# A change to a kernel

A Trainium2 kernel in raw Bass. Each change is traced through the code before it is run; then its result is given, and at the end why.

## The inputs

From the reference program:

~~~python
kernel_name = 'mk_conv_seq_d1_conv_nchw64_c0af1e'
_drawn_inputs = setup_inputs
def setup_inputs(seed: int = 0):
    np.random.seed(seed)
    _w = jnp.asarray
    def _rec_inputs():
        import jax
        import jax.numpy as jnp
        _gk = jax.random.key(seed)
        x = -0.000125 + 0.9999 * jax.random.normal(jax.random.fold_in(_gk, 1), (2, 64, 512, 512), jnp.float32)
        return x
    x = _rec_inputs()
    def _L0_conv_setup():
        import jax, jax.numpy as jnp
        import numpy as np
        from jax import lax
        _REC_LO = np.array([0.23037781330885523, 0.7148465705525415, 0.6308807679295904, -0.02798376941698385, -0.18703481171888114, 0.030841381835986965, 0.032883011666982945, -0.010597401784997278], dtype=np.float32)
        _DEC_LO = _REC_LO[::-1].copy()
        _DEC_HI = (_REC_LO * np.array([-1.0, 1.0] * 4, dtype=np.float32)).copy()
        _FLEN = 8
        _K = 0.1
        _LN_EPS = 1e-05
        def _dwt_last(x):
            pad = [(0, 0)] * (x.ndim - 1) + [(_FLEN - 1, _FLEN - 1)]
            xe = jnp.pad(x, pad, mode='symmetric')[..., 1:]
            L = xe.shape[-1]
            lhs = xe.reshape(-1, 1, L)
            rhs = jnp.stack([jnp.asarray(_DEC_LO[::-1]), jnp.asarray(_DEC_HI[::-1])])[:, None, :]
            y = lax.conv_general_dilated(lhs, rhs, window_strides=(2,), padding='VALID')
            y = y.reshape(x.shape[:-1] + (2, y.shape[-1]))
            return (y[..., 0, :], y[..., 1, :])
        def _dwt_axis(x, axis):
            x = jnp.swapaxes(x, axis, -1)
            a, d = _dwt_last(x)
            return (jnp.swapaxes(a, axis, -1), jnp.swapaxes(d, axis, -1))
        key = jax.random.key(seed)
        k1, k2, k3 = jax.random.split(key, 3)
        B, C, H, W = (2, 64, 512, 512)
        x = jax.random.normal(k1, (B, C, H, W), dtype=jnp.float32)
        conv_w = jax.random.normal(k2, (C, C), dtype=jnp.float32) * (1.0 / np.sqrt(C))
        conv_b = jax.random.normal(k3, (C,), dtype=jnp.float32) * 0.01
        ln_w = jnp.ones((C,), dtype=jnp.float32)
        ln_b = jnp.zeros((C,), dtype=jnp.float32)
        return {'x': x, 'conv_w': conv_w, 'conv_b': conv_b, 'ln_w': ln_w, 'ln_b': ln_b}
    _L0_conv_all = _L0_conv_setup()
    _L0_conv_in = {k: v for k, v in _L0_conv_all.items() if k in ('conv_w', 'conv_b', 'ln_w', 'ln_b', )}
    del _L0_conv_all
    return {
        "x": x,
        "L0_conv_conv_w": _L0_conv_in["conv_w"],
        "L0_conv_conv_b": _L0_conv_in["conv_b"],
        "L0_conv_ln_w": _L0_conv_in["ln_w"],
        "L0_conv_ln_b": _L0_conv_in["ln_b"],
    }
def setup_inputs(seed=0):
    import zlib
    import numpy as np
    out = dict(_drawn_inputs(seed))
    spreads = {'L0_conv_ln_w': (1.0, 0.2), 'L0_conv_ln_b': (0.0, 0.1)}
    factors = {'L0_conv_conv_b': 5.937}
    for name, (base, spread) in spreads.items():
        noise = np.random.default_rng([zlib.crc32(name.encode()), seed]).standard_normal(out[name].shape)
        drawn = base * np.exp(spread * noise) if base else spread * noise
        out[name] = jnp.asarray(drawn.astype(out[name].dtype))
    for name, factor in factors.items():
        out[name] = (out[name] * factor).astype(out[name].dtype)
    return out
~~~

## The kernel

This version passes the check below. Parts that the changes do not touch are left out, as marked.

~~~python
from contextlib import ExitStack
import concourse.bass as bass
from concourse import mybir
import numpy as np
F32 = mybir.dt.float32
F32R = mybir.dt.float32r
ALU = mybir.AluOpType
ACT = mybir.ActivationFunctionType
AX = mybir.AxisListType
B, C, H, W = 2, 64, 512, 512
P = 128
NIMG = B * C
TAPS = 8
# ... lines 14 to 26 stand in the diff
PAIRS = L + 1
RG = 4
TPS = B * RG
STEPS = PAIRS // RG
TRIPS = STEPS // 2
# ... lines 32 to 38 stand in the diff
    lo = np.array([0.23037781330885523, 0.7148465705525415, 0.6308807679295904, -0.02798376941698385,
                   -0.18703481171888114, 0.030841381835986965, 0.032883011666982945,
                   -0.010597401784997278], dtype=np.float32)
    hi = (lo * np.array([-1.0, 1.0] * 4, dtype=np.float32))[::-1]
    full = np.zeros((2, L, H), np.float32)
    for f, taps in enumerate((lo, hi)):
        for n in range(L):
            for k in range(TAPS):
                i = 2 * n - (TAPS - 2) + k
                i = -1 - i if i < 0 else 2 * H - 1 - i if i >= H else i
                full[f, n, i] += taps[k]
# ... lines 50 to 56 stand in the diff
    f = s - i
    return i, (0.0 if i < 0 else 1.0 if i + 1 >= L else 1.0 - f), (1.0 if i < 0 else 0.0 if i + 1 >= L else f)
def column_upsampler():
    up = np.zeros((MB, W), np.float32)
    for (w0, n), low in zip(SEG, SEGLOW):
        for w in range(w0, w0 + n):
            i, a, b = lerp(w)
            for k, v in ((i, a), (i + 1, b)):
                if v:
                    up[k - low, w] = v
    return up
def first_row(pair):
    return (8097 * pair - 2000) // 4096
def row_weights():
    f = np.zeros((2, C, PAIRS, 2), np.float32)
    seen = np.zeros(H, int)
    for pair in range(PAIRS):
        for g in range(2):
            h = tile_row(pair) + g
            i, a, b = lerp(h)
            if i + 1 == pair:
                seen[h] += 1
                f[0, :, pair, g], f[1, :, pair, g] = -a, -b
    assert (seen == 1).all()
    return f.reshape(P, 2 * PAIRS)
def tile_row(pair):
    return 0 if pair == 0 else H - 2 if pair == PAIRS - 1 else first_row(pair)
def selectors():
    p = np.arange(P)
    mean = np.zeros((P, TPS // VB, P // VB), np.float32)
    spread = np.zeros((P, TPS, P), np.float32)
    for v in range(TPS // VB):
        for at in (0, LOW):
            mean[p, v, at + 2 * v + p // C] = 1.0 / C
    for t in range(TPS):
        for at in (0, LOW):
# ... lines 93 to 100 stand in the diff
    with ExitStack() as ctx:
        def sb(name, shape, dt=F32):
            return ctx.enter_context(nc.sbuf_tensor(name, shape, dt))
# ... lines 104 to 109 stand in the diff
        mean_sel = sb("mean_sel", [P, TPS // VB, P // VB])
        spread_sel = sb("spread_sel", [P, TPS, P], F32R)
        minus_low = sb("minus_low", [P, 1])
        gate_one = sb("gate_one", [P, 1])
        ln_eps = sb("ln_eps", [P, 1])
        zero_row = sb("zero_row", [P, L])
        w_t = sb("w_t", [P, C])
        w_sum = sb("w_sum", [P, 1])
        w_cent = sb("w_cent", [P, C])
        b_rows = sb("b_rows", [P, C])
        b_sum = sb("b_sum", [P, 1])
        b_col = sb("b_col", [P, 1])
        b_cent = sb("b_cent", [P, 1])
# ... lines 123 to 133 stand in the diff
        q_lo = sb("q_lo", [MB, 2, 3, P], F32R)
        y_sq = sb("y_sq", [P, 2 * VB, W])
        y = sb("y", [P, 2, TPS, W])
        z = sb("z", [P, 2, TPS, W])
        def part(tensor, rows, at, shape):
            dims = [chr(ord("a") + i) for i in range(len(tensor.shape) - 1)]
            flat = tensor[:].rearrange(f"p {' '.join(dims)} -> p ({' '.join(dims)})")
            n = int(np.prod(shape))
            to = [chr(ord("a") + i) for i in range(len(shape))]
            ap = flat[0:rows, at:at + n].rearrange(f"p ({' '.join(to)}) -> p {' '.join(to)}",
# ... lines 144 to 156 stand in the diff
        vr = sb("vr", [P, W])
        vrr = sb("vrr", [P, W])
        rstd = sb("rstd", [P, W])
        r_hi = sb("r_hi", [P, W], F32R)
# ... lines 161 to 166 stand in the diff
        dve_chain = sem("dve_chain")
# ... lines 168 to 181 stand in the diff
        resid_done = sem("resid_done")
        scaled_done = sem("scaled_done")
        m_done = sem("m_done")
# ... lines 185 to 204 left out
        norm_done = sem("norm_done")
        relu_done = [sem(f"relu_done{b}") for b in range(B)]
# ... lines 207 to 217 stand in the diff
            return banks[:, 2 + t % 4, :]
        v_bank = banks[:, 6, :]
        def z_tile(k):
            return z[:, k // TPS % 2, k % TPS, :]
        bc_bank = banks[:, 7, :]
        @block.sync
        def _(sp):
            def load_image(i, u):
# ... lines 226 to 231 stand in the diff
            sp.dma_start(w_t[:], bass.AP(conv_wt.tensor, 0, [[0, 2], [C, C], [1, C]])).then_inc(const_in, 16)
            for col, src in ((b_col, conv_b), (lnw_col, ln_w), (lnb_col, ln_b)):
                sp.dma_start(col[:], bass.AP(src.tensor, 0, [[0, 2], [1, C], [1, 1]])).then_inc(const_in, 16)
            sp.dma_start(b_rows[:], bass.AP(conv_b.tensor, 0, [[0, P], [1, C]])).then_inc(const_in, 16)
            sp.wait_ge(cleared, 1)
# ... lines 237 to 248 stand in the diff
                    load_image(2 * p + u, u)
                    if store:
                        store_m(p - M_LAG, u)
            for p in range(1, M_LAG):
                images(p, store=False)
            with sp.Fori(M_LAG, NIMG // 2) as p:
                images(p)
            def load_x(step, u, t):
                b, r = t // RG, t % RG
                pair = RG * step + r
                low = tile_row(pair) if isinstance(step, int) else first_row(pair)
                if not (isinstance(step, int) and step < 2):
                    sp.wait_ge(y_done, TPS * step - 2 * TPS + t + 1)
                sp.dma_start(x_rows[r % 2 * C:(r % 2 + 1) * C, u, b, r // 2],
                             x[b, :, bass.ds(low, 2), :]).then_inc(xr_landed[u][b], 16)
            def load_m(step, u, b):
                if not (isinstance(step, int) and step < 2):
                    sp.wait_ge(q_done, TPS * step - 2 * TPS + RG * b + RG)
                for s in range(2):
                    src = m_dram[b * C:(b + 1) * C, bass.ds(RG * step + s, RG), :]
                    sp.dma_start(m_rows[s * C:(s + 1) * C, u, b], src).then_inc(mr_landed[u][b], 16)
            for t in range(RG):
# ... lines 271 to 292 stand in the diff
                for t in range(TPS):
                    if t % RG == 0:
                        load_m(n, u, t // RG)
                    load_x(n, u, t)
            for n in range(2, 6):
                step(n, n % 2)
# ... lines 299 to 307 stand in the diff
            def store_row(g, b, step, r, u):
                pair = RG * step + r
                low = tile_row(pair) if isinstance(pair, int) else first_row(pair)
                t = RG * b + r % RG
                pool.dma_start(out[b, :, bass.ds(low + g, 1), :].rearrange("c h w -> c (h w)"),
                               z[g * C:(g + 1) * C, u if r >= 0 else 1 - u, t, :]
                               ).then_inc(z_stored[g][b][r % 2], 16)
            def store_z(step, u, j):
                b, r = j % B, j // B
                if not (isinstance(step, int) and step == 0 and r == 0):
# ... lines 318 to 322 left out
            def step(n, u):
                for j in range(TPS):
                    store_z(n, u, j)
            step(0, 0)
            step(1, 1)
            with pool.Fori(1, TRIPS) as p:
# ... lines 329 to 331 left out
            for b in range(B):
                for i in range(2):
                    pool.wait_ge(z_stored[0][b][i], 16 * ((PAIRS - i) // 2))
# ... lines 335 to 382 stand in the diff
                if r == 0:
# ... lines 384 to 386 left out
                if not (isinstance(p, int) and p == 0 and k < 2):
                    pe.wait_ge(q_copied, 2 * TPS * p + k - 1)
                for s in range(3):
                    last = nc.tensor.matmul(q_bank(k)[:, s, :], m_rows[:, u, b, r, SEGLOW[s]:SEGLOW[s] + MB],
                                            w_rows[:, u, 2 * r:2 * r + 2, :].rearrange("p g c -> p (g c)"),
                                            start=True, stop=True)
                last.then_inc(q_done, 1)
            def conv_x_ready(p, k):
# ... lines 395 to 397 left out
                if not (isinstance(p, int) and p == 0 and k < 4):
                    pe.wait_ge(y_copied, 2 * TPS * p + k - 2)
            def conv_x(k):
                u, b, r = k // TPS, k % TPS // RG, k % RG
                for g in range(2):
                    for t in range(2):
                        rows = slice(t * C, (t + 1) * C)
                        nc.tensor.matmul(y_bank(k + t)[g * C:(g + 1) * C, :], w_cent[rows, :],
                                         x_rows[rows, u, b, r // 2, g, :],
                                         start=True, stop=False, skip_group_check=True)
            def up(p, k):
                o = y_bank(k)
                pe.wait_ge(q_copied, 2 * TPS * p + k + 1)
                for s, (w0, n) in enumerate(SEG):
                    for part in (q_hi, q_lo):
                        last = nc.tensor.matmul(o[:, w0:w0 + n], part[:, k % 2, s, :], up_w[:, w0:w0 + n],
                                                start=False, stop=(s == 2 and part is q_lo), skip_group_check=True)
                last.then_inc(y_done, 1)
            def variances(p, k):
# ... lines 417 to 420 left out
                for t in range(VB):
                    rows = slice(P // VB * t, P // VB * (t + 1))
                    last = nc.tensor.matmul(v_bank[rows, :], mean_sel[:, v, :], y_sq[:, (k + t) % (2 * VB), :],
                                            start=(v == 0), stop=(v == TPS // VB - 1))
                last.then_inc(v_done, 1)
            def spread(p, k, first=False):
# ... lines 427 to 429 left out
                if not (first and k < 1):
# ... lines 431 to 433 left out
            def trip(p, first=False, last=False):
                tiles = TPS if last else 2 * TPS
                for k in range(tiles):
                    if k % VB == 2 and not (first and k == 2):
# ... lines 438 to 440 left out
                    if not (last and k == tiles - 1):
# ... lines 442 to 444 left out
                    if not (first and k < LAG):
# ... lines 446 to 454 stand in the diff
                trip(p)
            trip(TRIPS, last=True)
# ... lines 457 to 459 left out
        @block.scalar
# ... lines 461 to 519 stand in the diff
                    act.wait_ge(y_done, 2 * TPS * p + k - 1)
                nc.scalar.copy(q_hi[:, k % 2], q_bank(k)).then_inc(qhi_done, 1)
            def square_y(p, k):
                act.wait_ge(y_done, 2 * TPS * p + k + 1)
                if k % VB == 0 and not (isinstance(p, int) and p == 0 and k < 2 * VB):
                    act.wait_ge(v_done, 2 * TPS // VB * p + k // VB - 1)
                nc.scalar.activation(y_sq[:, k % (2 * VB), :], y_bank(k), ACT.Square, bias=b_cent[:]
                                     ).then_inc(ysq_done, 1)
                if not (isinstance(p, int) and p == 0):
                    act.wait_ge(norm_done, 2 * TPS * p + k - 2 * TPS + 1)
                nc.scalar.activation(y[:, k // TPS, k % TPS, :], y_bank(k), ACT.Identity, scale=lnw_col[:],
                                     bias=b_scaled[:]).then_inc(y_copied, 1)
            def first_rsqrt(n, u, first):
                act.wait_ge(v_done, TPS // VB * n + TPS // VB)
                if not first:
                    act.wait_ge(rstd_done, n)
                nc.scalar.activation(lvar[:], v_bank, ACT.Ln, bias=ln_eps[:]).then_inc(lvar_done, 1)
                act.wait_ge(lvar_done, n + 1)
                nc.scalar.activation(r_try[:], lvar[:], ACT.Exp, scale=-0.5).then_inc(rtry_done, 1)
            def trip(p, first=False, last=False):
                tiles = TPS if last else 2 * TPS
                for k in range(tiles):
                    if not (last and k == tiles - 1):
                        copy_q(p, k + 1)
                    if k % TPS == 2 and not (first and k == 2):
                        first_rsqrt(2 * p + k // TPS - 1, 1 - k // TPS, first)
                    if k >= 1:
                        square_y(p, k - 1)
                    elif not first:
# ... lines 549 to 551 left out
            trip(0, first=True)
            with act.Fori(1, TRIPS) as p:
                trip(p)
            trip(TRIPS, last=True)
# ... lines 556 to 558 left out
        def _(dve):
# ... lines 560 to 585 stand in the diff
                    dve.wait_ge(rec_done, n)
                    nc.vector.scalar_tensor_tensor(resid[:], energy, GATE_ONE, rec[:, u],
# ... lines 588 to 621 stand in the diff
            nc.vector.reduce_sum(w_sum[:], w_t[:], AX.X)
            nc.vector.reduce_sum(b_sum[:], b_rows[:], AX.X).then_inc(dve_chain, 1)
            dve.wait_ge(dve_chain, 1)
            nc.vector.scalar_tensor_tensor(w_cent[:], w_sum[:].to_broadcast([P, C]), -1.0 / C, w_t[:],
                                           ALU.mult, ALU.add)
            nc.vector.scalar_tensor_tensor(b_cent[:], b_sum[:], -1.0 / C, b_col[:], ALU.mult, ALU.add
                                           ).then_inc(dve_chain, 1)
            dve.wait_ge(dve_chain, 2)
# ... lines 630 to 648 stand in the diff
                f = rows_f[:, bass.ds((2 * p + u) * WCOLS, WCOLS)]
                nc.vector.tensor_tensor(w_rows[:, u], f.unsqueeze(2).to_broadcast([P, WCOLS, C]),
                                        w_cent[:].unsqueeze(1).to_broadcast([P, WCOLS, C]),
                                        ALU.mult).then_inc(wr_done, 1)
            def relu(p, k):
                dve.wait_ge(norm_done, 2 * TPS * p + k + 1)
                zt = z_tile(k)
                nc.vector.tensor_scalar(zt, zt, lnb_col[:], 0.0, ALU.add, ALU.max
                                        ).then_inc(relu_done[k % TPS // RG], 16)
            def split_q(p, k):
                dve.wait_ge(qhi_done, 2 * TPS * p + k + 1)
                if not (isinstance(p, int) and p == 0 and k < 2):
# ... lines 661 to 663 left out
            def read_variance(n, u, first):
                dve.wait_ge(lvar_done, n + 1)
                if not first:
                    dve.wait_ge(vr_done, n)
                nc.vector.tensor_scalar(var[:], v_bank, LN_EPS, None, ALU.add).then_inc(var_done, 1)
            def newton(n, part):
                if part == 0:
                    dve.wait_ge(rtry_done, n + 1)
                    dve.wait_ge(var_done, n + 1)
                    nc.vector.tensor_tensor(vr[:], var[:], r_try[:], ALU.mult).then_inc(vr_done, 1)
                if part == 1:
                    dve.wait_ge(vr_done, n + 1)
                    nc.vector.scalar_tensor_tensor(vrr[:], vr[:], -0.5, r_try[:],
                                                   ALU.mult, ALU.mult).then_inc(vrr_done, 1)
                if part == 2:
                    dve.wait_ge(vrr_done, n + 1)
                    nc.vector.scalar_tensor_tensor(rstd[:], vrr[:], 1.5, r_try[:],
                                                   ALU.add, ALU.mult).then_inc(rstd_done, 1)
            def split_r(n, u, part):
# ... lines 683 to 687 left out
                if part == 1:
# ... lines 689 to 691 left out
                    nc.vector.scalar_tensor_tensor(r_parts[:, u, :], r_hi[:].bitcast(F32), minus_low[:], rstd[:],
                                                   ALU.mult, ALU.add).then_inc(r_done, 1)
            def normalise(p, k):
# ... lines 695 to 702 left out
                nc.vector.tensor_tensor(z_tile(k), bc_bank, y[:, k2 // TPS, k2 % TPS, :], ALU.mult).then_inc(norm_done, 1)
            def trip(p, first=False, last=False):
                tiles = TPS if last else 2 * TPS
                for k in range(tiles):
                    u, at = k // TPS, k % TPS
# ... lines 708 to 734 left out
            trip(0, first=True)
            trip(1)
            with dve.Fori(2, TRIPS) as p:
                trip(p)
            trip(TRIPS, last=True)
            read_variance(STEPS - 1, 0, False)
            for part in range(3):
                newton(STEPS - 1, part)
            for part in range(2):
                split_r(STEPS - 1, 0, part)
# ... lines 745 to 748 left out
_OUTS = [((B, C, H, W), 'float32')]
def kernel(**inputs):
# ... lines 751 to 755 left out
    arrays, args = {}, []
# ... lines 757 to 763 stand in the diff
        arrays[f"in_{name}_dram"] = a
# ... lines 765 to 768 left out
    build(nc, *args)
# ... lines 770 to 772 left out
~~~

## The check

Each version is built for the chip and then run in the instruction-level simulator with its race detector on. The run must end, and the outputs must be finite and agree with the reference within bounds. A version can fail by a data race, a semaphore race, a deadlock, NaN or inf, wrong values, a read of memory that it has not written, or a refusal by the build. The simulator fills memory that was never written with NaN and refuses most reads of bytes that still belong to an earlier tile.

## Change 1, to the kernel above

~~~diff
--- before.py
+++ after.py
@@ -14,13 +14,21 @@
 L = (H + TAPS - 1) // 2
 NB = H // P
 BW = P // 2 + 3
+HB = 64
+QW = HB // 2 + 3
 HALF = P + 3
-LAP = 2 * HALF - L
+MAIN = 2 * P
+TAIL = L - MAIN
+TIMG = 16
+TROWS = 6
+TP = TROWS * TIMG
+TGROUP = 64
+NTAIL = NIMG // TGROUP
+LAGS = 9
 K_GATE = 0.1
 LN_EPS = 1e-5
 GATE_ONE = 1.0 + 1e-8 / K_GATE ** 2
 MB = 88
-MSTART = [0, MB, 2 * HALF - MB]
 MPAD = L + 2
 SEG = [(0, 172), (172, 170), (342, 170)]
 SEGLOW = [0, 86, L - MB]
@@ -32,7 +40,7 @@
 WCOLS = 2 * RG
 VB = 4
 LOW = P // VB // 2
-M_LAG = 3
+M_LAG = 2
 Z_LAG = 5
 LAG = TPS + 6
 def filter_bands():
@@ -50,7 +58,11 @@
     bands = np.zeros((P, NB, 2, BW), np.float32)
     for q in range(NB):
         bands[:, q] = full[:, q * BW - 3 * q:q * BW - 3 * q + BW, q * P:(q + 1) * P].transpose(2, 0, 1)
-    return bands
+    sums = np.stack((bands, bands * np.array([1.0, -1.0], np.float32)[:, None]), axis=3)
+    tail = np.zeros((TROWS, TIMG, 2, TAIL, TIMG), np.float32)
+    for i in range(TIMG):
+        tail[:, i, :, :, i] = full[:, MAIN:, H - TROWS:].transpose(2, 0, 1)
+    return bands, sums, tail.reshape(TP, 2 * TAIL * TIMG)
 def lerp(n):
     s = (n + 0.5) * L / H - 0.5
     i = int(np.floor(s))
@@ -93,8 +105,9 @@
             spread[at + P // VB * (t % VB) + 2 * (t // VB) + p // C, t, p] = 1.0
     minus_low = -(p % (P // VB) >= LOW).astype(np.float32)[:, None]
     return mean, spread, minus_low
-def build(nc, x, conv_wt, conv_b, ln_w, ln_b, c_bands, c_up, c_rows, c_mean, c_spread, c_low, out):
+def build(nc, x, conv_wt, conv_b, ln_w, ln_b, c_bands, c_sums, c_tail, c_up, c_rows, c_mean, c_spread, c_low, out):
     m_dram = nc.dram_tensor("m_scratch", (NIMG, MPAD, L), F32, kind="Internal").ap()
+    x_tail = x.rearrange("b (k j i) h w -> i (b k j) h w", i=TIMG, j=TGROUP // TIMG)
     x_img = x.rearrange("b c (q p) w -> (b c) p q w", p=P)
     x_rows_of = x.rearrange("b c h w -> b h c w")
     out_rows_of = out.rearrange("b c h w -> b h c w")
@@ -104,6 +117,8 @@
         def sem(name):
             return ctx.enter_context(nc.semaphore(name))
         bands = sb("bands", [P, NB, 2, BW])
+        sums = sb("sums", [P, NB, 2, 2, BW])
+        tail_band = sb("tail_band", [TP, 2 * TAIL * TIMG])
         up_in = sb("up_in", [MB, W])
         up_w = sb("up_w", [MB, W], F32R)
         rows_f = sb("rows_f", [P, 2 * PAIRS])
@@ -123,11 +138,11 @@
         b_scaled = sb("b_scaled", [P, 1])
         lnw_col = sb("lnw_col", [P, 1])
         lnb_col = sb("lnb_col", [P, 1])
-        rec = sb("rec", [MB, 2, 3, L])
-        resid = sb("resid", [MB, 3, L])
-        scaled = sb("scaled", [MB, 3, L])
+        rec = sb("rec", [P, 2, 4, HALF])
+        resid = sb("resid", [P, 4, HALF])
+        scaled = sb("scaled", [P, 2, 2, HALF])
         x_rows = sb("x_rows", [P, 2, B, RG // 2, 2, W])
-        m_out = sb("m_out", [MB, 2, 3, L])
+        m_out = sb("m_out", [P, 2, 2, L])
         m_rows = sb("m_rows", [P, 2, B, RG, L])
         w_rows = sb("w_rows", [P, 2, WCOLS, C])
         q_hi = sb("q_hi", [MB, 2, 3, P], F32R)
@@ -144,13 +159,13 @@
                                                    **dict(zip(to[:-1], shape[:-1])))
             return ap, at + n
         x_in, _ = part(y, P, 0, (2, NB, W))
-        hfilt, _ = part(x_rows, P, 2 * TPS * W - 2 * NB * 2 * 2 * HALF, (2, NB, 2, 2 * HALF))
+        hfilt, _ = part(x_rows, P, 2 * TPS * W - 2 * NB * 2 * MAIN, (2, NB, 2, MAIN))
         spread_in, _ = part(x_rows, P, 0, (TPS, P))
-        sq, _ = part(y_sq, MB, 0, (3, 2, L))
-        uv, at = part(z, MB, 0, (2, 3, 2, L))
-        det, at = part(z, MB, at, (2, 3, L))
-        energy, at = part(z, MB, at, (3, L))
-        logd, _ = part(z, MB, at, (3, L))
+        sq, _ = part(y_sq, P, 0, (2, 2, 2, HALF))
+        sd, at = part(z, P, 0, (2, 2, 2, 2, HALF))
+        energy, at = part(z, P, at, (4, HALF))
+        logd, at = part(z, P, at, (4, HALF))
+        x_last, _ = part(z, TP, at, (NIMG // TIMG, W))
         var = sb("var", [P, W])
         lvar = sb("lvar", [P, W])
         r_try = sb("r_try", [P, W])
@@ -161,6 +176,7 @@
         r_parts = sb("r_parts", [P, 2, W], F32R)
         banks = ctx.enter_context(nc.psum_tensor("banks", [P, 8, 512], F32))
         bands_in = sem("bands_in")
+        sums_in = sem("sums_in")
         const_in = sem("const_in")
         cleared = sem("cleared")
         pads_out = sem("pads_out")
@@ -168,14 +184,17 @@
         ready = sem("ready")
         x_landed = [sem(f"x_landed{i}") for i in range(2)]
         m_stored = [sem(f"m_stored{i}") for i in range(2)]
+        tail_in = sem("tail_in")
+        tail_stored = sem("tail_stored")
+        first_done = sem("first_done")
+        upper_done = [sem(f"upper_done{j}") for j in range(4)]
+        unit_open = sem("unit_open")
         h_done = sem("h_done")
-        h_act = sem("h_act")
-        h_dve = sem("h_dve")
+        h_copied = [sem(f"h_copied{q}") for q in range(NB)]
+        w_done = sem("w_done")
+        sd_done = [sem(f"sd_done{k}") for k in range(2)]
         folded = sem("folded")
-        w_done = sem("w_done")
-        uv_done = sem("uv_done")
         sq_done = sem("sq_done")
-        det_done = sem("det_done")
         energy_done = sem("energy_done")
         log_done = sem("log_done")
         rec_done = sem("rec_done")
@@ -207,11 +226,12 @@
         NCONST = 10
         WREADY = 1
         block = ctx.enter_context(nc.Block())
-        def h_bank(col_block):
-            pair = banks[:, 2 * (col_block % 2):2 * (col_block % 2) + 2, 0:2 * HALF]
-            return pair.rearrange("p h (f n) -> p h f n", f=2)
-        def w_bank(row_block):
-            return banks[0:MB, 4 + 2 * (row_block % 2):6 + 2 * (row_block % 2), 0:L]
+        def h_bank(q):
+            return banks[:, q, :].rearrange("p (f n) -> p f n", f=2)
+        def w_bank(v):
+            return banks[:, 4 + v, 0:2 * HALF].rearrange("p (s n) -> p s n", s=2)
+        def w_banks(blk):
+            return banks[:, 4 + 2 * blk:6 + 2 * blk, 0:2 * HALF].rearrange("p h (s n) -> p h s n", s=2)
         def q_bank(t):
             return banks[0:MB, t % 2, 0:3 * P].rearrange("p (s m) -> p s m", s=3)
         def y_bank(t):
@@ -226,6 +246,7 @@
                 sp.dma_start(x_in[:, u], x_img[i]).then_inc(x_landed[u], 16)
             sp.dma_start(bands[:], c_bands).then_inc(bands_in, 16)
             load_image(0, 0)
+            sp.dma_start(sums[:], c_sums).then_inc(sums_in, 16)
             for dst, src in ((up_in[:], c_up), (rows_f[:], c_rows),
                              (mean_sel[:], c_mean), (spread_in, c_spread), (minus_low[:], c_low)):
                 sp.dma_start(dst, src).then_inc(const_in, 16)
@@ -237,12 +258,13 @@
             sp.dma_start(m_dram[:, 0, :], zero_row[:]).then_inc(pads_out, 16)
             sp.dma_start(m_dram[:, MPAD - 1, :], zero_row[:]).then_inc(pads_out, 16)
             load_image(1, 1)
+            sp.dma_start(tail_band[:], c_tail).then_inc(tail_in, 16)
+            for r in range(TROWS):
+                sp.dma_start(x_last[r * TIMG:(r + 1) * TIMG], x_tail[:, :, H - TROWS + r, :]).then_inc(tail_in, 16)
             def store_m(i2, u):
-                sp.wait_ge(m_done, 2 * i2 + u + 1)
-                for k, at, rows, n in ((0, 0, MB, 0), (1, 0, P - MB, MB),
-                                       (1, HALF - MB, L - MB - P, P), (2, 0, MB, L - MB)):
-                    sp.dma_start(m_dram[2 * i2 + u, 1 + n:1 + n + rows, :],
-                                 m_out[at:at + rows, u, k, :]).then_inc(m_stored[u], 16)
+                sp.wait_ge(m_done, 4 * i2 + 2 * u + 2)
+                sp.dma_start(m_dram[2 * i2 + u, 1:1 + MAIN, :].rearrange("(k p) n -> p k n", p=P),
+                             m_out[:, u]).then_inc(m_stored[u], 16)
             def images(p, store=True):
                 for u in range(2):
                     sp.wait_ge(h_done, 8 * p + NB * u - NB)
@@ -271,22 +293,21 @@
                 load_x(0, 0, t)
             sp.wait_ge(pads_out, 32)
             for u in range(2):
-                sp.wait_ge(m_stored[u], 4 * 16 * (C // 2))
+                sp.wait_ge(m_stored[u], 16 * (C // 2))
             for u in range(2):
                 load_m(u, u, 0)
             for i2 in range(NIMG // 2 - M_LAG, NIMG // 2 - 1):
                 for u in range(2):
                     store_m(i2, u)
-            sp.wait_ge(w_done, 3 * (NIMG - 1))
             for t in range(RG, TPS):
                 load_x(0, 0, t)
-            sp.wait_ge(w_done, 3 * NIMG)
+            sp.wait_ge(w_done, 4 * (NIMG + NTAIL))
             for t in range(TPS):
                 load_x(1, 1, t)
             for u in range(2):
                 store_m(NIMG // 2 - 1, u)
             for u in range(2):
-                sp.wait_ge(m_stored[u], 4 * 16 * (NIMG // 2))
+                sp.wait_ge(m_stored[u], 16 * (NIMG // 2))
             for u in range(2):
                 load_m(u, u, 1)
             def step(n, u):
@@ -299,9 +320,17 @@
             with sp.Fori(3, TRIPS) as p:
                 for u in range(2):
                     step(2 * p + u, u)
+            sp.wait_ge(tail_stored, 16 * TAIL * 2 * NTAIL)
             step(STEPS - 1, 0)
         @block.gpsimd
         def _(pool):
+            for i in range(NTAIL):
+                pool.wait_ge(m_done, 2 * (NIMG + i + 1))
+                for blk in range(2):
+                    img = TGROUP * i + 2 * TIMG * blk
+                    for n in range(TAIL):
+                        pool.dma_start(m_dram[img:img + 2 * TIMG, 1 + MAIN + n, :],
+                                       m_out[2 * TIMG * n:2 * TIMG * (n + 1), i % 2, blk, :]).then_inc(tail_stored, 16)
             def stored_before(g, b, step, r):
                 if not (isinstance(step, int) and RG * step + r < 0):
                     pool.wait_ge(z_stored[g][b][r % 2], 16 * (RG // 2) * step + 16 * (r // 2) + 16)
@@ -335,48 +364,114 @@
                     pool.wait_ge(z_stored[1][b][i], 16 * (PAIRS // 2))
         @block.tensor
         def _(pe):
-            def h_filters(i2, u, first=False):
-                pe.wait_ge(x_landed[u], 16 * i2 + 16)
+            def h_ready(i2, u, q):
+                if q == 0:
+                    pe.wait_ge(x_landed[u], 16 * i2 + 16)
+                if not (isinstance(i2, int) and 2 * i2 + u == 0):
+                    for c in (q, q + 1):
+                        pe.wait_ge(h_copied[c], 2 * i2 + u)
+            def w_ready(i2, u, blk):
+                if not (isinstance(i2, int) and 2 * i2 + u == 0):
+                    pe.wait_ge(sd_done[blk], 2 * i2 + u)
+            def h_part(u, r, q, k):
+                rows, at = slice(HB * r, HB * r + HB), HB // 2 * r
+                n = min(QW, MAIN - HB * k - at)
+                for c in range(2):
+                    last = nc.tensor.matmul(h_bank(q)[HB * c:HB * c + HB, :, HB * k + at:HB * k + at + n],
+                                            x_in[rows, u, k, P * q + HB * c:P * q + HB * c + HB],
+                                            bands[rows, k, :, at:at + n], start=(r == 0 and k == 0),
+                                            stop=(r == 1 and k == NB - 1), skip_group_check=True)
+                return last
+            def w_part(u, r, v, k):
+                rows, at = slice(HB * r, HB * r + HB), HB // 2 * r
+                blk, q, f = v // 2, 2 * (v % 2) + k // 2, k % 2
+                for c in range(2):
+                    last = nc.tensor.matmul(w_bank(v)[HB * c:HB * c + HB, :, HB * (k // 2) + at:HB * (k // 2) + at + QW],
+                                            hfilt[rows, u, q, 1 - f, P * blk + HB * c:P * blk + HB * c + HB],
+                                            sums[rows, q, f, :, at:at + QW], start=(r == 0 and k == 0),
+                                            stop=(r == 1 and k == 3), skip_group_check=True)
+                return last
+            def upper(i2, u, n):
+                n2, v, unit, k = i2 + u, 1 - u, n // 4, n % 4
+                if n % 8 == 0:
+                    if unit < NB:
+                        h_ready(n2, v, unit)
+                    else:
+                        w_ready(i2, u, unit // 2 - 2)
+                    pe.sem_inc(unit_open, 1)
+                last = h_part(v, 0, unit, k) if unit < NB else w_part(u, 0, unit - NB, k)
+                if n % 8 == 7:
+                    last.then_inc(first_done if isinstance(i2, int) and i2 < 0 else upper_done[n // 8], 1)
+            def lower(i2, u, n):
+                v, unit, k = 1 - u, n // 4, n % 4
+                if n % 8 == 0:
+                    if isinstance(i2, int) and i2 < 0:
+                        pe.wait_ge(first_done, n // 8 + 1)
+                    elif isinstance(i2, int) and i2 == NIMG // 2 - 1 and u == 1:
+                        pe.wait_ge(upper_done[n // 8], NIMG)
+                    else:
+                        pe.wait_ge(upper_done[n // 8], 2 * i2 + u + 1)
+                    pe.sem_inc(unit_open, 1)
+                last = h_part(v, 1, unit, k) if unit < NB else w_part(u, 1, unit - NB, k)
+                if k == 3:
+                    last.then_inc(h_done if unit < NB else w_done, 1)
+            def step(i2, u, after=True):
+                for n in range(8 * NB):
+                    if after or n >= 4 * NB:
+                        upper(i2, u, n)
+                    if n < LAGS:
+                        lower(i2 - 1 + u, 1 - u, 8 * NB - LAGS + n)
+                    elif after or n >= 4 * NB + LAGS:
+                        lower(i2, u, n - LAGS)
+            pe.wait_ge(bands_in, 16)
+            for n in range(4 * NB):
+                upper(-1, 1, n)
+                if n >= LAGS:
+                    lower(-1, 1, n - LAGS)
+            pe.wait_ge(sums_in, 16)
+            for n in range(8 * NB):
+                upper(0, 0, n)
+                if n < LAGS:
+                    lower(-1, 1, 4 * NB - LAGS + n)
+                else:
+                    lower(0, 0, n - LAGS)
+            step(0, 1)
+            with pe.Fori(1, NIMG // 2 - 1) as p:
+                step(p, 0)
+                step(p, 1)
+            step(NIMG // 2 - 1, 0)
+            step(NIMG // 2 - 1, 1, after=False)
+            for n in range(LAGS):
+                lower(NIMG // 2 - 1, 1, 8 * NB - LAGS + n)
+            def h_tail(i):
                 for q in range(NB):
-                    if not (first and q < 2):
-                        done = 8 * i2 + NB * u + q - 1
-                        pe.wait_ge(h_act, done)
-                        pe.wait_ge(h_dve, done)
-                    o = h_bank(q)
-                    for k in range(NB):
-                        n = 64 * (k % 2)
-                        last = nc.tensor.matmul(o[:, k // 2, :, n:n + BW], x_in[:, u, k, q * P:(q + 1) * P],
-                                                bands[:, k], start=(k % 2 == 0), stop=(k % 2 == 1),
-                                                skip_group_check=True)
+                    pe.wait_ge(h_copied[q], NIMG + i)
+                    for j in range(TGROUP // TIMG):
+                        o = banks[:, q, 0:TGROUP // TIMG * TP].rearrange("p (f k n j i) -> p f k n j i", f=2, k=2, n=TAIL, j=2)
+                        last = nc.tensor.matmul(o[:, :, j // 2, :, j % 2],
+                                                x_last[:, TGROUP // TIMG * i + j, P * q:P * q + P],
+                                                tail_band[:].rearrange("p (f n i) -> p f n i", f=2, n=TAIL),
+                                                start=True, stop=True)
                     last.then_inc(h_done, 1)
-            def w_filters(i2, u, first=False):
-                pe.wait_ge(folded, 2 * i2 + u + 1)
-                for k in range(3):
-                    if not (first and k < 2):
-                        done = 6 * i2 + 3 * u + k - 1
-                        pe.wait_ge(uv_done, done)
-                    o = w_bank(3 * u + k)
-                    for f in range(2):
-                        for q in range(NB):
-                            last = nc.tensor.matmul(o[:, f, 64 * q:64 * q + BW],
-                                                    hfilt[:, u, q, 1 - f, MSTART[k]:MSTART[k] + MB],
-                                                    bands[:, q, f, :], start=(q == 0), stop=(q == NB - 1),
-                                                    skip_group_check=True)
+            def w_tail(i):
+                parts = hfilt[:, i % 2].rearrange("p q f n -> p q (f n)")[:, :, 0:TGROUP // TIMG * TP].rearrange(
+                    "p q (f k m) -> p q f k m", f=2, k=2)
+                for copied in h_copied:
+                    pe.wait_ge(copied, NIMG + i + 1)
+                for v in range(4):
+                    if v % 2 == 0:
+                        pe.wait_ge(sd_done[v // 2], NIMG + i)
+                    for k in range(4):
+                        blk, q, f = v // 2, 2 * (v % 2) + k // 2, k % 2
+                        last = nc.tensor.matmul(w_bank(v)[0:TP, :, HB * (k // 2):HB * (k // 2) + BW],
+                                                parts[:, q, 1 - f, blk], sums[:, q, f],
+                                                start=(k == 0), stop=(k == 3), skip_group_check=True)
                     last.then_inc(w_done, 1)
-            pe.wait_ge(bands_in, 16)
-            h_filters(0, 0, first=True)
-            h_filters(0, 1)
-            w_filters(0, 0, first=True)
-            h_filters(1, 0)
-            w_filters(0, 1)
-            with pe.Fori(1, NIMG // 2 - 1) as p:
-                h_filters(p, 1)
-                w_filters(p, 0)
-                h_filters(p + 1, 0)
-                w_filters(p, 1)
-            h_filters(NIMG // 2 - 1, 1)
-            w_filters(NIMG // 2 - 1, 0)
-            w_filters(NIMG // 2 - 1, 1)
+            pe.wait_ge(tail_in, 16 * (TROWS + 1))
+            for i in range(NTAIL):
+                h_tail(i)
+            for i in range(NTAIL):
+                w_tail(i)
             def conv_m(p, k):
                 p, k = p + k // (2 * TPS), k % (2 * TPS)
                 u, b, r = k // TPS, k % TPS // RG, k % RG
@@ -446,9 +541,8 @@
                         spread(p, k - LAG, first)
                     up(p, k)
             pe.wait_ge(ready, WREADY)
-            for bank_user in (h_act, h_dve):
-                pe.wait_ge(bank_user, NB * NIMG)
-            pe.wait_ge(uv_done, 3 * NIMG)
+            for bank_user in (*h_copied, *sd_done):
+                pe.wait_ge(bank_user, NIMG + NTAIL)
             conv_m(0, 0)
             trip(0, first=True)
             with pe.Fori(1, TRIPS) as p:
@@ -461,59 +555,69 @@
         def _(act):
             nc.scalar.preload_act_table_set("natural_log_exp_and_others")
             act.wait_ge(cleared, 1)
-            def copy_h(i2, u, q):
+            def copy_h(i2, u, q, n=2 * MAIN):
                 act.wait_ge(h_done, 8 * i2 + NB * u + q + 1)
-                if q == 0 and not (isinstance(i2, int) and i2 == 0):
-                    act.wait_ge(w_done, 6 * i2 + 3 * u - 3)
-                nc.scalar.copy(hfilt[:, u, q, :, 0:HALF], h_bank(q)[:, 0]).then_inc(h_act, 1)
-            def copy_uv(i2, u, k):
-                act.wait_ge(w_done, 6 * i2 + 3 * u + k + 1)
-                if k == 0 and not (isinstance(i2, int) and i2 == 0):
-                    act.wait_ge(det_done, 2 * i2 + u - 1)
-                    act.wait_ge(sq_done, 2 * i2 + u - 1)
-                nc.scalar.copy(uv[:, u, k], w_bank(3 * u + k)).then_inc(uv_done, 1)
+                if q == 1 and not (isinstance(i2, int) and i2 == 0):
+                    act.wait_ge(w_done, 8 * i2 + 4 * u - 4)
+                nc.scalar.copy(hfilt[:, u, q].rearrange("p f n -> p (f n)")[:, 0:n], banks[:, q, 0:n]).then_inc(h_copied[q], 1)
+            def copy_sd(i2, u, blk):
+                act.wait_ge(w_done, 8 * i2 + 4 * u + 2 * blk + 2)
+                if blk == 0 and not (isinstance(i2, int) and i2 == 0):
+                    act.wait_ge(scaled_done, 2 * i2 + u - 1)
+                nc.scalar.copy(sd[:, u, blk].rearrange("p h s n -> p h (s n)"),
+                               banks[:, 4 + 2 * blk:6 + 2 * blk, 0:2 * HALF]).then_inc(sd_done[blk], 1)
             def squares(i2, u):
-                act.wait_ge(uv_done, 6 * i2 + 3 * u + 3)
-                if not (isinstance(i2, int) and i2 == 0 and u == 0):
+                act.wait_ge(folded, 2 * i2 + u + 1)
+                if not (isinstance(i2, int) and 2 * i2 + u == 0):
                     act.wait_ge(energy_done, 2 * i2 + u)
-                nc.scalar.activation(sq, uv[:, u], ACT.Square, scale=1.0 / K_GATE).then_inc(sq_done, 1)
+                nc.scalar.activation(sq, sd[:, u], ACT.Square, scale=0.5 ** 0.5 / K_GATE).then_inc(sq_done, 1)
             def log(i2, u):
                 act.wait_ge(energy_done, 2 * i2 + u + 1)
-                if not (isinstance(i2, int) and i2 == 0 and u == 0):
+                if not (isinstance(i2, int) and 2 * i2 + u == 0):
                     act.wait_ge(rec_done, 2 * i2 + u)
-                nc.scalar.activation(logd, energy, ACT.Ln, bias=gate_one[0:MB, :]).then_inc(log_done, 1)
+                nc.scalar.activation(logd, energy, ACT.Ln, bias=gate_one[:]).then_inc(log_done, 1)
             def exp(i2, u):
                 act.wait_ge(log_done, 2 * i2 + u + 1)
                 if not (isinstance(i2, int) and i2 == 0):
-                    act.wait_ge(m_done, 2 * i2 + u - 1)
+                    act.wait_ge(m_done, 4 * i2 + 2 * u - 2)
                 nc.scalar.activation(rec[:, u], logd, ACT.Exp, scale=-1.0).then_inc(rec_done, 1)
             def step(i2, u, before=True, after=True):
                 n2, b2, v = i2 + u, i2 - 1 + u, 1 - u
-                for q in range(NB):
-                    if after:
-                        copy_h(n2, v, q)
-                    if before and q == 1:
-                        squares(b2, v)
-                for k in range(3):
-                    copy_uv(i2, u, k)
-                    if before and k == 0:
-                        log(b2, v)
-                    if before and k == 1:
-                        exp(b2, v)
-            for q in range(NB):
+                if before:
+                    copy_sd(b2, v, 1)
+                if after:
+                    copy_h(n2, v, 1)
+                if before:
+                    squares(b2, v)
+                if after:
+                    copy_h(n2, v, 3)
+                if before:
+                    log(b2, v)
+                copy_sd(i2, u, 0)
+                if before:
+                    exp(b2, v)
+            for q in (1, 3):
                 copy_h(0, 0, q)
             step(0, 0, before=False)
             step(0, 1)
-            step(1, 0)
-            step(1, 1)
-            with act.Fori(2, NIMG // 2 - 1) as p:
+            with act.Fori(1, NIMG // 2 - 1) as p:
                 step(p, 0)
                 step(p, 1)
             step(NIMG // 2 - 1, 0)
             step(NIMG // 2 - 1, 1, after=False)
+            copy_sd(NIMG // 2 - 1, 1, 1)
+            for i in range(NTAIL):
+                for q in (1, 3):
+                    copy_h(NIMG // 2, i, q, TGROUP // TIMG * TP)
             squares(NIMG // 2 - 1, 1)
             log(NIMG // 2 - 1, 1)
             exp(NIMG // 2 - 1, 1)
+            for i in range(NTAIL):
+                for blk in range(2):
+                    copy_sd(NIMG // 2, i, blk)
+                squares(NIMG // 2, i)
+                log(NIMG // 2, i)
+                exp(NIMG // 2, i)
             def copy_q(p, k):
                 act.wait_ge(q_done, 2 * TPS * p + k + 1)
                 if not (isinstance(p, int) and p == 0 and k < 2):
@@ -560,26 +664,23 @@
             nc.vector.memset(gate_one[:], GATE_ONE)
             nc.vector.memset(ln_eps[:], LN_EPS)
             nc.vector.memset(zero_row[:], 0.0).then_inc(cleared, 1)
-            def copy_h(i2, u, q):
+            def copy_h(i2, u, q, n=2 * MAIN):
                 dve.wait_ge(h_done, 8 * i2 + NB * u + q + 1)
                 if q == 0 and not (isinstance(i2, int) and i2 == 0):
-                    dve.wait_ge(w_done, 6 * i2 + 3 * u - 3)
-                nc.vector.tensor_copy(hfilt[:, u, q, :, HALF:2 * HALF], h_bank(q)[:, 1]).then_inc(h_dve, 1)
+                    dve.wait_ge(w_done, 8 * i2 + 4 * u - 4)
+                nc.vector.tensor_copy(hfilt[:, u, q].rearrange("p f n -> p (f n)")[:, 0:n], banks[:, q, 0:n]
+                                      ).then_inc(h_copied[q], 1)
             def fold(i2, u):
-                dve.wait_ge(h_act, 8 * i2 + NB * u + NB)
-                dve.wait_ge(h_dve, 8 * i2 + NB * u + NB)
-                both = hfilt[:, u, :, :, HALF:HALF + LAP]
-                nc.vector.tensor_tensor(both, both, hfilt[:, u, :, :, HALF - LAP:HALF], ALU.add).then_inc(folded, 1)
-            def detail(i2, u):
-                dve.wait_ge(uv_done, 6 * i2 + 3 * u + 3)
-                if not (isinstance(i2, int) and i2 == 0):
-                    dve.wait_ge(scaled_done, 2 * i2 + u - 1)
-                nc.vector.tensor_tensor(det[:, u], uv[:, u, :, 0, :], uv[:, u, :, 1, :], ALU.add).then_inc(det_done, 1)
+                for done in sd_done:
+                    dve.wait_ge(done, 2 * i2 + u + 1)
+                nc.vector.tensor_tensor(sd[:, u, :, 1, :, 0:HALF - P], sd[:, u, :, 0, :, P:HALF],
+                                        sd[:, u, :, 1, :, 0:HALF - P], ALU.add).then_inc(folded, 1)
             def energies(i2, u):
                 dve.wait_ge(sq_done, 2 * i2 + u + 1)
-                if not (isinstance(i2, int) and i2 == 0 and u == 0):
+                if not (isinstance(i2, int) and 2 * i2 + u == 0):
                     dve.wait_ge(resid_done, 2 * i2 + u)
-                nc.vector.tensor_tensor(energy, sq[:, :, 0, :], sq[:, :, 1, :], ALU.add).then_inc(energy_done, 1)
+                parts = sq.rearrange("p k h s n -> p (k h) s n")
+                nc.vector.tensor_tensor(energy, parts[:, :, 0], parts[:, :, 1], ALU.add).then_inc(energy_done, 1)
             def gate(i2, u, part):
                 n = 2 * i2 + u + 1
                 if part == 0:
@@ -588,34 +689,38 @@
                                                    ALU.add, ALU.mult).then_inc(resid_done, 1)
                 if part == 1:
                     dve.wait_ge(resid_done, n)
-                    dve.wait_ge(det_done, n)
-                    nc.vector.scalar_tensor_tensor(scaled[:], resid[:], -2.0, det[:, u],
+                    nc.vector.scalar_tensor_tensor(scaled[:].rearrange("p k h n -> p (k h) n"), resid[:], -2.0,
+                                                   sd[:, u].rearrange("p k h s n -> p (k h) s n")[:, :, 0],
                                                    ALU.add, ALU.mult).then_inc(scaled_done, 1)
                 if part == 2:
                     dve.wait_ge(scaled_done, n)
-                    if not (isinstance(i2, int) and i2 == 0):
-                        dve.wait_ge(m_stored[u], 4 * 16 * i2)
-                    nc.vector.tensor_tensor(m_out[:, u], scaled[:], rec[:, u], ALU.mult).then_inc(m_done, 1)
+                    if isinstance(i2, int) and i2 >= NIMG // 2:
+                        dve.wait_ge(m_stored[u], 16 * (NIMG // 2))
+                    elif not (isinstance(i2, int) and i2 == 0):
+                        dve.wait_ge(m_stored[u], 16 * i2)
+                    r = rec[:, u].rearrange("p (k h) n -> p k h n", k=2)
+                    nc.vector.tensor_tensor(m_out[:, u, :, 0:P], scaled[:, :, 0, 0:P], r[:, :, 0, 0:P], ALU.mult
+                                            ).then_inc(m_done, 1)
+                    nc.vector.tensor_tensor(m_out[:, u, :, P:L], scaled[:, :, 1], r[:, :, 1], ALU.mult
+                                            ).then_inc(m_done, 1)
             def step(i2, u, before=True, after=True):
                 n2, b2, v = i2 + u, i2 - 1 + u, 1 - u
-                two_before = not (isinstance(i2, int) and i2 == 0)
-                for q in range(NB):
-                    if after:
-                        copy_h(n2, v, q)
-                    if two_before and q == 1:
-                        gate(i2 - 1, u, 0)
-                    if before and q == 2:
-                        energies(b2, v)
+                two_before = not (isinstance(i2, int) and 2 * i2 + u < 2)
+                if before:
+                    fold(b2, v)
+                if two_before:
+                    gate(i2 - 1, u, 0)
+                    gate(i2 - 1, u, 1)
                 if after:
-                    fold(n2, v)
+                    copy_h(n2, v, 0)
+                if two_before:
+                    gate(i2 - 1, u, 2)
+                if after:
+                    copy_h(n2, v, 2)
                 if before:
-                    detail(b2, v)
-                if two_before:
-                    gate(i2 - 1, u, 1)
-                    gate(i2 - 1, u, 2)
-            for q in range(NB):
+                    energies(b2, v)
+            for q in (0, 2):
                 copy_h(0, 0, q)
-            fold(0, 0)
             dve.wait_ge(const_in, 16 * NCONST)
             nc.vector.tensor_copy(spread_sel[:], spread_in)
             nc.vector.tensor_copy(up_w[:], up_in[:])
@@ -630,19 +735,25 @@
             nc.vector.tensor_tensor(b_scaled[:], b_cent[:], lnw_col[:], ALU.mult).then_inc(ready, 1)
             step(0, 0, before=False)
             step(0, 1)
-            step(1, 0)
-            step(1, 1)
-            with dve.Fori(2, NIMG // 2 - 1) as p:
+            with dve.Fori(1, NIMG // 2 - 1) as p:
                 step(p, 0)
                 step(p, 1)
             step(NIMG // 2 - 1, 0)
             step(NIMG // 2 - 1, 1, after=False)
+            fold(NIMG // 2 - 1, 1)
             for part in range(3):
                 gate(NIMG // 2 - 1, 0, part)
+            for i in range(NTAIL):
+                for q in (0, 2):
+                    copy_h(NIMG // 2, i, q, TGROUP // TIMG * TP)
             energies(NIMG // 2 - 1, 1)
-            detail(NIMG // 2 - 1, 1)
             for part in range(3):
                 gate(NIMG // 2 - 1, 1, part)
+            for i in range(NTAIL):
+                fold(NIMG // 2, i)
+                energies(NIMG // 2, i)
+                for part in range(3):
+                    gate(NIMG // 2, i, part)
             def row_weights_of(p, u, first=False):
                 if not first:
                     dve.wait_ge(q_done, 2 * TPS * p + TPS * u - TPS)
@@ -757,7 +868,8 @@
     given = [(name, inputs[name]) for name in _INS]
     given[1] = ("conv_w_transposed", _np.asarray(given[1][1]).T)
     mean, spread, minus_low = selectors()
-    given += [("bands", filter_bands()), ("up", column_upsampler()), ("rows", row_weights()),
+    bands, sums, tail = filter_bands()
+    given += [("bands", bands), ("sums", sums), ("tail", tail), ("up", column_upsampler()), ("rows", row_weights()),
               ("mean", mean), ("spread", spread), ("minus_low", minus_low)]
     for name, a in given:
         a = _np.ascontiguousarray(a)
~~~

### Trace

1. Hunks, in order.
- Constants: HB=64, QW=35, MAIN=256, TAIL=3, TP=96, LAGS=9, NTAIL=2, M_LAG 3→2. L=259, HALF=131.
- Tables: `filter_bands` also returns `sums` and `tail`; `x_tail` view.
- SBUF: `sums` and `tail_band` are new; `rec`, `resid`, `scaled`, `m_out` are reshaped; aliases `hfilt`, `sq`, `sd`, `energy`, `logd`, `x_last` are relaid.
- Semaphores: `sums_in`, `tail_in`, `tail_stored`, `first_done`, `upper_done`, `unit_open`, `h_copied`, `sd_done` come in; `h_act`, `h_dve`, `uv_done`, `det_done` go.
- PSUM: h in banks 0-3, w in banks 4-7.
- SP: one store per image, new tail loads, changed counts. Pool: tail stores.
- PE: 64-row halves interleaved with lag 9, then tail matmuls. ACT and DVE: new copy, fold and gate schedules.

2. Space. `rec`+`resid`+`scaled`+`m_out` were 18648 B and are now 4192+2096+2096+4144=12528 B. The additions are 4288+384=4672 B, so the total shrinks. In `z`: 2096+524+524+4096=7240 of 8192 floats. `hfilt` takes 4096..8191 of `x_rows`, exactly the u=1 half. Removing the wait before `load_x(0, 0, t)` for b=1 (floats 2048..4095) therefore exposes nothing. `load_x(1,1,t)` waits `w_done` 4*130=520, the last reader.

3. Bands. Input i feeds outputs (i-1)/2..(i+6)/2. Rows 0..63 of block k give 64k..64k+34, which is at=0 and 35 columns. Rows 64..127 give 64k+32..64k+66, which is at=32 and 35 columns. For k=3, r=1 the width is min(35, 256-192-32)=32. The width-direction unit ends at 64+32+35=131, inside HALF. Outputs 256..258 read rows 506..511 after reflection, and TROWS=6 covers them.

4. Arithmetic. `sums` is [P,NB,f,s,BW], so s=0 is u+v and s=1 is u-v. Squares sum to 2(u²+v²), matched by `scale=0.5 ** 0.5 / K_GATE`. The old detail u+v is s=0, read by gate part 1. Half 0 covers columns 0..130 and half 1 covers 128..258. `fold` adds half 0's 128:131 into half 1's 0:3, and the outputs use 0:P from half 0 and all 131 of half 1. This is right.

5. PSUM bits. Only r=0, k=0 has `start`. It clears the bank for its two quadrants, once for each c. The Trainium skill's PSUM page says later matmuls then overwrite clear columns and add on set ones, so columns 32..34 accumulate correctly and first-touched columns overwrite.

6. Can r=0 and r=1 matmuls meet in one bank? The PSUM page warns of that collision. Upper n uses bank pair n//8; lower uses (n-9)//8, or pair 2 or 3 for 23+n. At n=0 the pairs are 0 against 2, at n=8 they are 1 against 3, and at n=9 they are 1 against 0. They never coincide. Lower n%8==0 waits `upper_done[n//8]` ≥ 2*i2+u+1, incremented by upper's n%8==7 matmul two slots before. Prologue `first_done` is 1, 2 for lower 0, 8. The final step gives `upper_done[2]` and `[3]` the value 128, and lower(63,1,16) at n=25 wants 128. A pair reopens only after `h_copied` or `sd_done`.

7. Who orders w_part's `hfilt` reads? `w_ready` waits only for `sd_done`. In ordinary steps, upper n=0 and 8 call `h_ready` for the next image, which needs all `h_copied` ≥ current+1. The last step (63,1,after=False) skips those. Can image 127 be read before DVE's `copy_h(63,1,0)` and `(63,1,2)`?

8. Follow `w_ready(63,1,0)`: `sd_done[0]` ≥127, ACT's copy_sd(63,0,0). On ACT this stands after copy_h(63,1,1), copy_h(63,1,3) and log(62,1). That log waits `energy_done` ≥126. DVE's energies(62,1) is the last item of step(63,0), after both `copy_h` calls. The PSUM page states VectorE and ScalarE queues are strict FIFO, and the DVE page says an unheld next op can start early. The energies operation is preceded by a semaphore wait on `sq_done` and the two copies write only ahead of it on the same pipeline. The chain closes, though indirectly, for image 127.

9. Slot reuse. `copy_h` for image m waits `w_done` ≥4(m-1), so image m-2 is consumed. `copy_sd` waits `scaled_done` ≥m-1, which follows rec, log, energy and squares of m-2. `exp` waits `m_done` ≥2m-2, two per image. `energies` waits `resid_done` ≥m. SP reloads `x_in` at `h_done` ≥4(m-1). All agree with four units per image.

10. Steady cycle, step s. PE n=0 wants copies 0 and 1 of image s, n=8 copies 2 and 3, both from step s-1. ACT copy_sd(s-1, blk 0) needs `w_done` 4(s-1)+2, reached at PE step s, n=0. Block 1 is reached at n=8, before n=24 needs it. DVE gate of s-2 needs the store of s-4, which SP issued earlier with M_LAG=2. At p=1 symbolic waits are 0 or met. No cycle.

11. Stores. `store_m` waits 4*i2+2u+2, matching two increments. `m_stored` reaches 16*64. DVE waits 16*i2 before rewriting a slot, so one store per semaphore is in flight and ≥512 means the first 32 landed.

12. Tail geometry. Bank columns are (f k n j i)=384. Partition n*32+j*16+i goes to images 64i+32blk.., row 257+n, which matches `x_tail`'s i (b k j) order. `x_last` lands under `tail_in` 16*7, awaited. The four start matmuls in one bank use disjoint columns and accumulate nothing. `w_tail` writes 96 partitions; the copy of 128 reads image 127's finite leftovers, which are never stored.

13. Tail deadlock? DVE gate(64,0,2) wants `m_stored[0]` ≥1024, the store of 126, which SP issues after `w_done` 520. That needs w_tail(1), hence `sd_done` ≥129: copy_sd(64,0) wants `scaled_done` ≥127 from gate(63,0,1). None of this waits on gate(64,0,2). SP then stores at `m_done` 254 and 256. Pool waits 258 and 260. `tail_stored` is 16*12=192, as awaited. Rows 257.. are first read in step 64; step 63 ends at row 256.

14. Handover to the second phase. PE waits all `h_copied` and `sd_done` ≥130. `z`, `y` and `y_sq` are rewritten only after `q_copied`, behind DVE's last gate. `sums` has its own semaphore and NCONST stays 10.

15. Operand forms. `fold` has three free dims (2,2,3). `squares` has four contiguous free dims, collapsible to one run; whether the builder collapses them is not shown, and neither is `pe.sem_inc`. Tiles start at partitions 0 or 64, legal for K=M=64.

16. Nothing printed fails. The riskiest access is image 127's `hfilt` read, closed by `act.wait_ge(energy_done, 2 * i2 + u + 1)` ahead of copy_sd(63,0,0). The remaining doubt is operand dimensionality. The forecast is a pass.

Verdict before the run: it passes the check (chance of passing: 77 in 100).

### Result

The version deadlocked.

~~~text
DeadlockException: Deadlock detected!
simulate(): machine quiescent with 21 timeline(s) still parked — deadlock:
  core 0 I-1072: parked on SemWait { wait: SyncWait { sync_type: semaphore, id: 121, ant_name: Some("h_copied1"), wait_mode: sem_ge_imm, wait_value: Some(1), wait_reg: None }, receive_overhead_ns: 12 }
  core 0 I-2818: parked on SemWait { wait: SyncWait { sync_type: semaphore, id: 119, ant_name: Some("h_done"), wait_mode: sem_ge_imm, wait_value: Some(2), wait_reg: None }, receive_overhead_ns: 8 }
  core 0 I-3418: parked on SemWait { wait: SyncWait { sync_type: semaphore, id: 119, ant_name: Some("h_done"), wait_mode: sem_ge_imm, wait_value: Some(3), wait_reg: None }, receive_overhead_ns: 7 }
[cut]
~~~

## Trying a fix

The printed part of the message has I-1072 waiting for `h_copied1` ≥ 1, I-2818 for `h_done` ≥ 2 and I-3418 for `h_done` ≥ 3; the rest is cut. The code makes these PE's `h_ready(0, 1, 0)`, ACT's `copy_h(0, 0, 1)` and DVE's `copy_h(0, 0, 2)`. The first PE loop ends at `lower(-1, 1, 6)`, so `h_done` is 1. The added second loop calls `upper(0, 0, 0)` before `lower(-1, 1, 7)`, whose increment makes it 2. At n=8, `upper(0, 0, 8)` would likewise wait for `h_copied[3]` before `lower(-1, 1, 15)`. `step` has a whole w half between, so only the prologue closes this cycle. Each lower part must precede the upper part that reopens its banks; swapping the calls keeps the copy waits and the interleaving.

~~~diff
--- before.py
+++ after.py
@@ -431,9 +431,9 @@
             pe.wait_ge(sums_in, 16)
             for n in range(8 * NB):
-                upper(0, 0, n)
                 if n < LAGS:
                     lower(-1, 1, 4 * NB - LAGS + n)
                 else:
                     lower(0, 0, n - LAGS)
+                upper(0, 0, n)
             step(0, 1)
             with pe.Fori(1, NIMG // 2 - 1) as p:
~~~

Now `lower(-1, 1, 7)` precedes the waits for `h_copied[0]` and `h_copied[1]`, and `lower(-1, 1, 15)` precedes those for banks 2 and 3. `first_done` is already 2, and `lower(0, 0, n - LAGS)` needs only upper parts issued earlier, so the swap adds no wait cycle or row-tile meeting in a bank. Later steps and the tail count through on paper. The remaining risk is a race in the tail or the handover that the deadlock hid; a pass is likelier. Chance of passing: 80 in 100.

The patched version passed the check.

The run confirms that the prologue order was the fault and that the check met no second one. The patched version was not run on a chip. The patch cures the cycle and keeps lag and interleaving. It gives up a little issue order: every `lower` of that loop now precedes its `upper`, though n=0 and n=8 are the indices that needed it. Moving `upper(0, 0, n)` last in the `n < LAGS` branch alone would do; no run tested that.

## Why change 1 failed

The deciding rule is program order against a semaphore wait: an engine blocked in a wait cannot issue the later instruction whose increment, through other engines, would release it. The Trainium skill's TensorE page says matmuls start and complete in program order and only LDWEIGHTS is pulled ahead, so a chip should hang too (not run). Before the change, `h_filters` issued a bank's matmuls from start to stop before any wait to reuse it.

The trace in hindsight. Step 6 went wrong, and step 10 did not catch it. Step 6 took the lower half as "(n-9)//8, or pair 2 or 3 for 23+n" and concluded "They never coincide." In the prologue the call is `lower(-1, 1, 4 * NB - LAGS + n)`, which is 7+n. At n=0 `upper` 0 and `lower` 7 both use pair 0, and at n=8 `upper` 8 and `lower` 15 both use pair 1. The step's own closing fact, that a pair reopens only after `h_copied`, then gives the cycle.

Step 10 tested a steady step and wrote "No cycle". There the lagging indices 23..31 are w units, which the prologue's are not.

Step 16's "Nothing printed fails" falls with these. The sizes in step 2 and the tail counts in step 13 recount correctly.

To carry over. When a software-pipelined loop is given a lag and a separate prologue, count each semaphore through the first trips in issue order. Check that the increments behind every wait do not depend on work that the waiting engine issues only after that wait, since the steady loop's indices do not describe the prologue.
